# A change to a kernel

A Trainium2 kernel in raw Bass for eight cores. Each change is traced through the code before it is run; then its result is given, and at the end why.

## The inputs

From the reference program:

~~~python
kernel_name = 'mk_sandwich_d1_jaxref_2048_3e9a0f'
def setup_inputs(seed: int = 0):
    np.random.seed(seed)
    _w = jnp.asarray
    def _L0_attn_setup():
        import jax, jax.numpy as jnp
        import numpy as np
        B, T, D_MODEL = (4, 2048, 2048)
        NUM_HEADS, HEAD_SIZE = (16, 128)
        MODEL_SIZE = 2048
        key = jax.random.key(seed)
        ks = jax.random.split(key, 9)
        s = 0.02 / np.sqrt(D_MODEL)
        so = 0.02 / np.sqrt(NUM_HEADS * HEAD_SIZE)
        return {'query': jax.random.normal(ks[0], (B, T, D_MODEL), jnp.float32), 'w_q': jax.random.normal(ks[1], (D_MODEL, NUM_HEADS * HEAD_SIZE), jnp.float32) * s, 'b_q': jnp.zeros((NUM_HEADS * HEAD_SIZE,), jnp.float32), 'w_k': jax.random.normal(ks[2], (D_MODEL, NUM_HEADS * HEAD_SIZE), jnp.float32) * s, 'b_k': jnp.zeros((NUM_HEADS * HEAD_SIZE,), jnp.float32), 'w_v': jax.random.normal(ks[3], (D_MODEL, NUM_HEADS * HEAD_SIZE), jnp.float32) * s, 'b_v': jnp.zeros((NUM_HEADS * HEAD_SIZE,), jnp.float32), 'w_o': jax.random.normal(ks[4], (NUM_HEADS * HEAD_SIZE, MODEL_SIZE), jnp.float32) * so, 'b_o': jnp.zeros((MODEL_SIZE,), jnp.float32)}
    _L0_attn_in = _L0_attn_setup()
    def _L0_ffn_setup():
        import jax, jax.numpy as jnp
        import numpy as np
        ZERO_POINT = 128.0
        def _dequant(wq, scale):
            return (wq.astype(jnp.float32) - ZERO_POINT) * scale[:, None]
        key = jax.random.key(seed)
        ks = jax.random.split(key, 7)
        H, I = (2048, 8192)
        B, S = (2, 2048)
        hidden_state = jax.random.normal(ks[0], (B, S, H), dtype=jnp.float32)
        gate_w = jax.random.randint(ks[1], (I, H), 0, 256, dtype=jnp.int32)
        up_w = jax.random.randint(ks[2], (I, H), 0, 256, dtype=jnp.int32)
        down_w = jax.random.randint(ks[3], (H, I), 0, 256, dtype=jnp.int32)
        gate_scale = jax.random.uniform(ks[4], (I,), dtype=jnp.float32) * 0.02
        up_scale = jax.random.uniform(ks[5], (I,), dtype=jnp.float32) * 0.02
        down_scale = jax.random.uniform(ks[6], (H,), dtype=jnp.float32) * 0.02
        return {'hidden_state': hidden_state, 'gate_w': gate_w, 'gate_scale': gate_scale, 'up_w': up_w, 'up_scale': up_scale, 'down_w': down_w, 'down_scale': down_scale}
    _L0_ffn_in = _L0_ffn_setup()
    _d = {
        "L0_attn_query": _L0_attn_in["query"],
        "L0_attn_w_q": _L0_attn_in["w_q"],
        "L0_attn_b_q": _L0_attn_in["b_q"],
        "L0_attn_w_k": _L0_attn_in["w_k"],
        "L0_attn_b_k": _L0_attn_in["b_k"],
        "L0_attn_w_v": _L0_attn_in["w_v"],
        "L0_attn_b_v": _L0_attn_in["b_v"],
        "L0_attn_w_o": _L0_attn_in["w_o"],
        "L0_attn_b_o": _L0_attn_in["b_o"],
        "L0_ffn_gate_w": _L0_ffn_in["gate_w"],
        "L0_ffn_gate_scale": _L0_ffn_in["gate_scale"],
        "L0_ffn_up_w": _L0_ffn_in["up_w"],
        "L0_ffn_up_scale": _L0_ffn_in["up_scale"],
        "L0_ffn_down_w": _L0_ffn_in["down_w"],
        "L0_ffn_down_scale": _L0_ffn_in["down_scale"],
    }
    _x0 = _d["L0_attn_query"]
    _d["L0_attn_query"] = jax.random.normal(jax.random.fold_in(jax.random.key(seed), 1), (8, 4096, 2048), dtype=_x0.dtype)
    del _x0
    return _d
~~~

## The kernel

This version passes the check below. Parts that the changes do not touch are left out, as marked.

~~~python
import numpy as np
from contextlib import ExitStack
import concourse.bass as bass
import concourse.mybir as mybir
from concourse.bass_utils import run_bass_kernel_spmd
F32 = mybir.dt.float32
BF16 = mybir.dt.bfloat16
I32 = mybir.dt.int32
AF = mybir.ActivationFunctionType
ALU = mybir.AluOpType
AX = mybir.AxisListType
T = 4096
D = 2048
NH = 16
FF = 8192
NC = D // 128
NI = FF // 128
NG = T // 512
NT = T // 128
NS = NH * NG
EPS = 1e-5
QSCALE = float(1.0 / np.sqrt(128.0))
SHIFT = 35.0
NCONV = 384
NB = 8
LN_EXP = "natural_log_exp_and_others"
def units(s):
    return 2 * (s % NG) + 2 if 0 <= s < NS else 0
UBASE = [0]
for _s in range(NS):
    UBASE.append(UBASE[-1] + units(_s))
NU = UBASE[NS]
PACE = [(0, 2.3), (5, 3.32), (11, 4.35), (19, 5.35), (72, 10.3)]
PACE_END = [(0, 2.3), (5, 3.32), (11, 4.35), (19, 5.35), (28, 6.3), (40, 7.3), (54, 8.3),
            (72, 8.4)]
def begun(h, t):
    pace = PACE_END if h == NH - 1 else PACE
    for (t0, f0), (t1, f1) in zip(pace, pace[1:]):
        if t <= t1:
            return NG * h + f0 + (f1 - f0) * (t - t0) / (t1 - t0)
def filler_block(p):
    out = []
    if p == 0:
        for i in range(4):
            out += [("TR", i, 0), ("TR", i, 1)]
    kqv = [(k, p, dc) for k in "KQV" for dc in range(NC)] if p < NS else [("", p, 0)]
    for n, f in enumerate(kqv):
        if p >= 1:
            if n == 0:
                out.append(("RQ", p - 1))
            if n == 4 or p == NS:
                out.append(("SR", p - 1))
            if n == 6 or p == NS:
                out.append(("VT", p - 1))
            if n == 10 or p == NS:
                out.append(("MH", p - 1))
        if n == 20:
            out.append(("SK", p))
        if n == 28:
            out.append(("NK", p))
        if n == 32:
            out.append(("RK", p))
        if n == 36:
            out.append(("SQ", p))
        if n == 44:
            out.append(("NQ", p))
        if p < NS:
            out.append(f)
        if p < NG - 1 and n % 6 == 2:
            i = 4 * (p + 1) + n // 12
            out.append(("TR", i, n // 6 % 2))
    return out
def deal():
    line = []
    for p in range(NS + 1):
        blk = filler_block(p)
        line += [(p + 0.25 * k / len(blk) if p == NS else p + k / len(blk), f)
                 for k, f in enumerate(blk)]
    out = {-1: [[]]}
    early = set()
    due = []
    def put(sl, f):
        if f in early:
            return
        if f in due:
            due.remove(f)
        elif due and f[0] in ("VT", "L", "NQ", "NK", "TR"):
            early.add(due[0])
            sl.append(due.pop())
        sl.append(f)
        if f[0] in ("NK", "NQ"):
            due.append(("R" + f[0][1], f[1]))
# ... lines 93 to 96 left out
    cv = 0
    for s in range(NS):
        h, g = s // NG, s % NG
        n_slots = units(s)
        out[s] = []
        for n in range(n_slots):
            sl = []
            if n == 1 and s >= 1:
                put(sl, ("L", s - 1))
            goal = begun(h, g * g + g + n + 1)
            while at < len(line) and line[at][0] < goal:
                put(sl, line[at][1])
                at += 1
            if n == min(2, n_slots - 1) and s >= 1:
                sl.append(("OB", s - 1))
            u = UBASE[s] + n
            while cv < NCONV and u >= 46 and cv * 1092 < (u - 46) * NCONV:
                sl.append(("CV", cv))
                cv += 1
            out[s].append(sl)
    out[NS] = [[("L", NS - 1), ("OB", NS - 1)]]
    return out
SLOTS = deal()
STEPS = list(range(-1, NS + 1))
IN_ORDER = [f for s in STEPS for sl in SLOTS[s] for f in sl]
ITEM = {}
# ... lines 123 to 125 left out
MISC = {}
for _f in IN_ORDER:
    if _f[0] in ("VT", "L", "NQ", "NK", "TR"):
        MISC[_f] = len(MISC)
MISC_AT = {j: f for f, j in MISC.items()}
XBUF = [i % 3 if i < 27 else (i - 27) % 2 for i in range(NT)]
XUSE = [XBUF[:i].count(XBUF[i]) for i in range(NT)]
XPREV = [max([j for j in range(i) if XBUF[j] == XBUF[i]], default=None) for i in range(NT)]
def build():
    nc = bass.Bass("TRN2", target_bir_lowering=False)
    def dram(name, shape, dt, kind):
        return nc.dram_tensor(name, shape, dt, kind=kind).ap()
# ... lines 138 to 140 left out
    bq_h = dram("bq", [128, NH], F32, "ExternalInput")
    bk_h = dram("bk", [128, NH], F32, "ExternalInput")
    bv_h = dram("bv", [128, NH], F32, "ExternalInput")
# ... lines 144 to 147 left out
    gs_h = dram("gs", [128, NI], F32, "ExternalInput")
    us_h = dram("us", [128, NI], F32, "ExternalInput")
    ds_h = dram("ds", [D], F32, "ExternalInput")
# ... lines 151 to 157 left out
    def conv_ends(k):
        if k < 256:
            ic, r = k // 4, k % 4
            a, b = (wgi_h, wg_h) if r < 2 else (wui_h, wu_h)
            lo = 8 * (r % 2)
            return a[ic][:, lo:lo + 8, :], b[ic][:, lo:lo + 8, :], (8, 128)
        m = k - 256
        c, q, r = m // 32, (m // 2) % 16, m % 2
        return (wdi_h[c][q][:, 2 * r:2 * r + 2, :], wd_h[c][q][:, 2 * r:2 * r + 2, :],
                (2, 512))
    ctx = ExitStack()
    with ctx:
        E = ctx.enter_context
        base = [16512]
        def region(size):
            at = base[0]
            base[0] += size
            return at
        XT = region(131072)
        KV = region(20480)
        QB = region(3072)
        VB = region(2048)
        WB = region(16384)
        ST = region(12288)
        CV = region(4096)
        PB = region(6144)
        AC = region(4096)
        HL = region(2048)
        OR = region(2048)
        LR = region(2048)
        OB = region(2048)
        SQ = region(2048)
        def sb(name, free, dt, at):
            return nc.alloc_sbuf_tensor_at(name, [128] + list(free), dt, offset=at)
        def small(name, n, dt=F32):
            size = n * (2 if dt == BF16 else 4)
            return sb(name, [n], dt, region((size + 31) // 32 * 32))
# ... lines 195 to 208 left out
        ob = [sb(f"ob{i}", [512], BF16, OB + 1024 * i) for i in range(2)]
        sqq = sb("sqq", [512], BF16, SQ)
        sqk = sb("sqk", [512], BF16, SQ + 1024)
        xin = [sb(f"xin{i}", [D], F32, at) for i, at in
               enumerate((ST, ST + 8192, XT + 16384 * 7 + 8192))]
        xn_a = [sb(f"xn{i}", [D], BF16, XT + 16384 * 7 + 4096 * i) for i in range(2)]
        xn_b = sb("xnb", [D], BF16, KV + 8 * 1024)
        wo_t = sb("wo_t", [NH, D], BF16, XT)
        og = [sb(f"og{i}", [NH, 512], BF16, XT + 65536 + 16384 * i) for i in range(2)]
        bo_t = sb("bo_t", [D], F32, XT + 98304)
        xr = [sb(f"xr{i}", [D], F32, XT + 98304 + 8192 * (1 + i)) for i in range(2)]
        osb = [sb("osb0", [D], F32, XT + 98304 + 24576), sb("osb1", [D], F32, KV)]
        x1t = [sb(f"x1t{i}", [D], F32, KV + 8192 * (1 + i)) for i in range(2)]
# ... lines 222 to 227 left out
        ds_t = sb("ds_t", [D], F32, XT + 90112)
        wdp = [sb(f"wdp{i}", [4, 512], BF16, XT + 98304 + 4096 * i) for i in range(8)]
        dsb = [sb(f"dsb{i}", [D], F32, KV + 8192 * i) for i in range(4)]
        XB = [PB, KV + 32768]
# ... lines 232 to 235 left out
        FS = KV + 49152
        st4 = sb("st4", [4, 24], F32, FS)
        mv4 = sb("mv4", [4, 2], F32, FS + 512)
        lt4 = sb("lt4", [4], F32, FS + 544)
        rs4 = sb("rs4", [4], F32, FS + 576)
        nm4 = sb("nm4", [4], F32, FS + 608)
        ident = small("ident", 128, BF16)
        mask2 = small("mask2", 256, BF16)
        ones = small("ones", 128, BF16)
        ioi = sb("ioi", [128], I32, ST)
        ioj = sb("ioj", [128], I32, ST + 512)
        eps_t = small("eps_t", 1)
        zero_t = small("zero_t", 1)
        bq_t = small("bq_t", NH)
        bk_t = small("bk_t", NH)
        bv_t = small("bv_t", NH)
        gs_t = small("gs_t", NI)
        us_t = small("us_t", NI)
        st_t = small("st", 96)
        sc = small("sc", 25)
        def cell(n):
            return sc[:, n:n + 1]
# ... lines 258 to 263 left out
        ps_s = [E(nc.psum_tensor(f"ps_s{n}", [128, 1024], F32)) for n in range(2)]
        ps_o = E(nc.psum_tensor("ps_o", [128, 512], F32))
        ps_m = E(nc.psum_tensor("ps_m", [128, 512], F32))
        ps_r = [E(nc.psum_tensor(f"ps_r{n}", [128, 512], F32)) for n in range(2)]
# ... lines 268 to 272 left out
        def sem(name):
            return E(nc.semaphore(name))
        const = sem("const")
        io_rdy = sem("io_rdy")
        cst_ld = sem("cst_ld")
        pe_s, pe_pv, pe_it, pe_ms = sem("pe_s"), sem("pe_pv"), sem("pe_it"), sem("pe_ms")
        pe_w, pe_tr = sem("pe_w"), sem("pe_tr")
# ... lines 280 to 282 left out
        ac_rl, ac_rs, ac_xn, ac_cv = sem("ac_rl"), sem("ac_rs"), sem("ac_xn"), sem("ac_cv")
# ... lines 284 to 306 left out
        ds_ld = sem("ds_ld")
        xb_ld = [sem(f"xb_ld{n}") for n in range(2)]
        xs_ld = [sem(f"xs_ld{n}") for n in range(4)]
        out_st = [sem(f"out_st{n}") for n in range(4)]
        block = E(nc.Block())
        def xn_of(t):
            return xn_a[t % 2] if t < 28 else xn_b
        def wi_of(kind, p):
            return 3 * (p // NG) + "KQV".index(kind)
        def xs_slot(b, tt):
            if b < NB - 1:
                return 2 * (b % 2) + tt % 2
            return 2 * ((b + tt // 2) % 2) + tt % 2
        XS_USE = {}
# ... lines 321 to 324 left out
        def bset(k):
            return bank[0:4] if k % 2 == 0 else bank[4:8]
        @block.tensor
        def _(t):
            def score(u, s, n):
# ... lines 330 to 336 left out
                k0 = s - g
                def key(kt):
                    return kb[(k0 + kt // 4) % 10][:, kt % 4 * 128:kt % 4 * 128 + 128]
                if n < 2 * g:
# ... lines 341 to 365 left out
                def val(kt):
                    return vb[(k0 + kt // 4) % 10][:, kt % 4 * 128:kt % 4 * 128 + 128]
# ... lines 368 to 401 left out
            def filler(f):
                kind = f[0]
                if kind in "KQV":
                    _, p, dc = f
                    j = ITEM[f[:2]]
                    wi = wi_of(kind, p)
                    if dc == 0:
                        if j >= 2:
                            t.wait_ge(ac_ev, j - 1)
                        if p % NG == 0:
                            t.wait_ge(w_ld[wi % 4], 16 * (wi // 4 + 1))
                        if p < NG and kind == "K":
                            t.wait_ge(ac_tx, 4 * p + 4)
                            t.wait_ge(dv_ev, 4 * p + 4)
                    ins = t.matmul(ps_r[j % 2][:], lhsT=wb[wi % 4][:, dc, :],
                                   rhs=xT[p % NG][:, dc, :],
                                   start=(dc == 0), stop=(dc == NC - 1))
                    if dc == NC - 1:
                        ins.then_inc(pe_it, 1)
                elif kind == "TR":
                    _, i, half = f
                    t.wait_ge(ac_xn, i + 1)
                    misc_free(f)
                    for c in range(8):
                        lo = (8 * half + c) * 128
                        ins = t.transpose(ps_mb[:, 128 * c:128 * c + 128],
                                          xn_of(i)[:, lo:lo + 128], ident[:])
                    ins.then_inc(pe_ms, 1)
                elif kind == "VT":
                    q = f[1]
                    misc_free(f)
                    t.wait_ge(ac_ev, ITEM[("V", q)] + 1)
                    for c in range(4):
                        ins = t.transpose(ps_mb[:, 128 * c:128 * c + 128],
                                          vT[q % 2][:, 128 * c:128 * c + 128], ident[:])
                    ins.then_inc(pe_ms, 1)
                elif kind == "L":
                    misc_free(f)
                    t.wait_ge(dv_hl, f[1] + 1)
                    t.matmul(ps_m[:], lhsT=ones[:], rhs=hi_t[:], start=True, stop=False)
                    ins = t.matmul(ps_m[:], lhsT=ones[:], rhs=lo_t[:],
                                   start=False, stop=True)
                    ins.then_inc(pe_ms, 1)
                elif kind == "NK":
                    misc_free(f)
                    t.wait_ge(dv_sq, 2 * f[1] + 1)
                    ins = t.matmul(ps_m[:], lhsT=ones[:], rhs=sqk[:], start=True, stop=True)
                    ins.then_inc(pe_ms, 1)
                elif kind == "NQ":
                    misc_free(f)
                    t.wait_ge(dv_sq, 2 * f[1] + 2)
                    ins = t.matmul(ps_m[:], lhsT=ones[:], rhs=sqq[:], start=True, stop=True)
                    ins.then_inc(pe_ms, 1)
# ... lines 455 to 470 left out
            def o_tr(i):
                t.wait_ge(ac_x2, i + 1)
                for half in range(2):
                    r = 2 * i + half
                    if r >= 2:
                        t.wait_ge(ac_tr, r - 1)
                    for c in range(8):
                        lo = (8 * half + c) * 128
                        ins = t.transpose(ps_rb[half][:, 128 * c:128 * c + 128],
                                          xn2[i % 2][:, lo:lo + 128], ident[:])
                    ins.then_inc(pe_tr, 1)
# ... lines 482 to 498 left out
            for b in range(NB):
# ... lines 500 to 523 left out
                for c in range(4):
                    bk4 = bset(b + c + 1)
                    for icq in range(16):
                        di = (4 * b + c) * 16 + icq
                        t.wait_ge(wd_ld[di % 8], 16 * (di // 8 + 1))
                        for kk in range(4):
                            ic = 4 * icq + kk
                            if c == 0 and ic in (0, 62, 63):
                                t.wait_ge(dv_h, b * NI + max(ic + 1, 62))
                            for tt in range(4):
                                if ic == 0:
                                    if c == 1:
                                        t.wait_ge(dv_h, (b + 1) * NI)
                                    elif c >= 2:
                                        t.wait_ge(dv_d, 4 * (4 * b + c - 2) + tt + 1)
# ... lines 539 to 548 left out
        def _(a):
            def rstd(n, c, seen):
                a.wait_ge(dv_ag, seen)
                a.activation(out=rs_c[c], in_=mv[c][:, 1:2], func=AF.Ln, bias=eps_t[:],
                             scale=1.0).then_inc(ac_rl, 1)
                a.wait_ge(ac_rl, n)
                a.activation(out=rs_c[c], in_=rs_c[c], func=AF.Exp, bias=zero_t[:],
                             scale=-0.5).then_inc(ac_rs, 1)
            def ln_rstd(i):
                if i >= 2:
                    a.wait_ge(ac_xn, i - 1)
                rstd(i + 1, i % 2, i + 1)
            def ln_apply(i):
                a.wait_ge(dv_nm, i + 1)
                if 2 <= i < 28:
                    a.wait_ge(pe_ms, MISC[("TR", i - 2, 1)] + 1)
                elif i > 28:
                    a.wait_ge(pe_ms, MISC[("TR", i - 1, 1)] + 1)
                a.activation(out=xn_of(i)[:], in_=xin[XBUF[i]][:], func=AF.Identity,
                             bias=nm_c[i % 2], scale=rs_c[i % 2]).then_inc(ac_xn, 1)
            def exp(u, s, n):
                g = s % NG
                a.wait_ge(pe_s, u + 1)
                if u >= 3:
                    a.wait_ge(pe_pv, u - 2)
                    a.wait_ge(dv_l, u - 2)
                if n == 0:
                    a.wait_ge(dv_mh, s + 1)
                w = 256 if n == 2 * g + 1 else 1024
                a.activation(out=pb[u % 3][:, 0:w], in_=ps_s[u % 2][:, 0:w], func=AF.Exp,
                             bias=mh_c[s % 4], scale=1.0).then_inc(ac_exp, 1)
            def oraw_out(s):
                a.wait_ge(pe_pv, UBASE[s + 1])
                if s >= 1:
                    a.wait_ge(dv_ob, s)
                a.copy(out=oraw[:], in_=ps_o[:]).then_inc(ac_or, 1)
            def filler(f):
                kind = f[0]
                if kind == "TR":
                    _, i, half = f
                    if half == 0:
                        p, lo = i // 4, i % 4 * 128
                        a.wait_ge(pe_ms, MISC[f] + 1)
                        a.copy(out=xT[p][:, 0:8, lo:lo + 128],
                               in_=ps_mb.rearrange("p (c t) -> p c t", t=128)
                               ).then_inc(ac_tx, 1)
                    elif i + 1 < NT:
                        ln_rstd(i + 1)
                        ln_apply(i + 1)
                elif kind in "KQV":
                    if f[2] == NC - 1:
                        p = f[1]
                        h = p // NG
                        j = ITEM[f[:2]]
                        a.wait_ge(pe_it, j + 1)
                        src = ps_r[j % 2][:]
                        if kind == "Q":
                            if p >= 3:
                                a.wait_ge(dv_sq, 2 * (p - 3) + 2)
                            a.activation(out=qb[p % 3][:], in_=src, func=AF.Identity,
                                         bias=bq_t[:, h:h + 1], scale=QSCALE
# ... lines 610 to 618 left out
                elif kind == "VT":
                    q = f[1]
                    a.wait_ge(pe_ms, MISC[f] + 1)
                    a.copy(out=vb[q % 10][:], in_=ps_mb[:, 0:512]).then_inc(ac_vt, 1)
                elif kind == "SR":
# ... lines 624 to 630 left out
                elif kind == "L":
                    s = f[1]
                    a.wait_ge(pe_ms, MISC[f] + 1)
                    a.activation(out=lr[:], in_=ps_m[:], func=AF.Ln, bias=zero_t[:],
                                 scale=1.0).then_inc(ac_ln, 1)
# ... lines 636 to 641 left out
                    if k >= 2:
                        a.wait_ge(c_st[0], 16 * (k // 2))
                    a.activation(out=cvt[0][:], in_=stg[k % 3][:], func=AF.Copy,
                                 bias=-128.0, scale=1.0).then_inc(ac_cv, 1)
            a.preload_act_table_set(LN_EXP)
            a.wait_ge(const, 1)
            ln_rstd(0)
            ln_apply(0)
            for s in STEPS:
                for n, sl in enumerate(SLOTS[s]):
                    if 0 <= s < NS:
                        u = UBASE[s] + n
                        if n == 0 and s >= 1:
                            oraw_out(s - 1)
# ... lines 656 to 665 left out
            def o_norm(i):
                if i >= 1:
                    a.wait_ge(ac_on, i)
                rstd(NT + 2 * i + 1, 2, NT + 2 * i + 1)
                a.wait_ge(dv_nm, NT + 2 * i + 1)
                a.activation(out=osb[i % 2][:], in_=osb[i % 2][:], func=AF.Identity,
                             bias=nm_c[2], scale=rs_c[2]).then_inc(ac_on, 1)
            def x_norm(i):
                if i >= 1:
                    a.wait_ge(ac_x2, i)
                rstd(NT + 2 * i + 2, 3, NT + 2 * i + 2)
                a.wait_ge(dv_nm, NT + 2 * i + 2)
                if i >= 2:
                    a.wait_ge(pe_tr, 2 * i - 2)
                a.activation(out=xn2[i % 2][:], in_=x1t[i % 2][:], func=AF.Identity,
                             bias=nm_c[3], scale=rs_c[3]).then_inc(ac_x2, 1)
            def x_take(i):
                if i >= 2:
                    a.wait_ge(x2_st[i % 2], 16 * (i // 2))
                for half in range(2):
                    a.wait_ge(pe_tr, 2 * i + half + 1)
                    a.copy(out=x2t[i % 2][:, 1024 * half:1024 * half + 1024],
                           in_=ps_rb[half]).then_inc(ac_tr, 1)
# ... lines 689 to 693 left out
            def block_rstd(b):
                a.preload_act_table_set(LN_EXP)
                a.wait_ge(dv_a4, 4 * b + 4)
                if b >= 1:
                    a.wait_ge(ac_ap, 4 * b)
                a.activation(out=lt4[:], in_=mv4[:, :, 1], func=AF.Ln, bias=eps_t[:],
                             scale=1.0).then_inc(ac_rl, 1)
                a.wait_ge(ac_rl, 3 * NT + b + 1)
                a.activation(out=rs4[:], in_=lt4[:], func=AF.Exp, bias=zero_t[:],
                             scale=-0.5).then_inc(ac_r4, 1)
                a.preload_act_table(AF.Silu)
            def block_norm(b, tt):
                a.wait_ge(dv_n4, b + 1)
                a.activation(out=dsb[tt][:], in_=dsb[tt][:], func=AF.Identity,
                             bias=nm4[:, tt:tt + 1], scale=rs4[:, tt:tt + 1]
                             ).then_inc(ac_ap, 1)
# ... lines 710 to 731 left out
        def _(v):
            def ln_stats(i):
                v.wait_ge(x_ld[XBUF[i]], 16 * (XUSE[i] + 1))
                if i >= 2:
                    v.wait_ge(dv_nm, i - 1)
                for c in range(4):
                    ins = v.bn_stats(out=stats[i % 2][:, 6 * c:6 * c + 6],
                                     in_=xin[XBUF[i]][:, 512 * c:512 * c + 512])
                ins.then_inc(dv_st, 1)
                v.wait_ge(dv_st, i + 1)
                v.bn_aggr(out=mv[i % 2], in_=stats[i % 2]).then_inc(dv_ag, 1)
            def nmr(n, c):
                v.wait_ge(ac_rs, n)
                v.scalar_tensor_tensor(out=nm_c[c], in0=mv[c][:, 0:1], scalar=-1.0,
                                       in1=rs_c[c], op0=ALU.mult, op1=ALU.mult
                                       ).then_inc(dv_nm, 1)
            def row_sum(u, s, n):
# ... lines 749 to 777 left out
                else:
                    v.wait_ge(dv_mk, 2 * s + 2)
                    v.wait_ge(dv_l, u)
                    v.tensor_tensor(out=acc[:, 256:512], in0=acc[:, 256:512],
                                    in1=p[:, 0:256], op=ALU.add).then_inc(dv_l, 1)
            def row_fold(s):
                v.wait_ge(dv_l, UBASE[s + 1])
                v.tensor_tensor(out=acc[:, 0:512], in0=acc[:, 0:512],
                                in1=acc[:, 512:1024], op=ALU.add).then_inc(dv_t, 1)
                v.wait_ge(dv_t, 3 * s + 2)
                if s >= 1:
                    v.wait_ge(pe_ms, MISC[("L", s - 1)] + 1)
                v.tensor_copy(out=hi_t[:], in_=acc[:, 0:512]).then_inc(dv_t, 1)
                v.wait_ge(dv_t, 3 * s + 3)
                v.tensor_tensor(out=lo_t[:], in0=acc[:, 0:512], in1=hi_t[:],
                                op=ALU.subtract).then_inc(dv_hl, 1)
            def mask(u, s, n):
                p = pb[u % 3]
                v.wait_ge(ac_exp, u + 1)
                if n == 2 * (s % NG):
                    v.tensor_tensor(out=p[:, 512:768], in0=p[:, 512:768], in1=mask2[:],
                                    op=ALU.mult)
                v.tensor_tensor(out=p[:, 0:128], in0=p[:, 0:128], in1=mask2[:, 0:128],
                                op=ALU.mult).then_inc(dv_mk, 1)
            def bound(q):
                v.wait_ge(ac_sq, q + 1)
                v.tensor_scalar(out=mh_c[q % 4], in0=bb_c, scalar1=-1.01, scalar2=SHIFT,
                                op0=ALU.mult, op1=ALU.add).then_inc(dv_mh, 1)
            def o_out(s):
                v.wait_ge(ac_lr, s + 1)
                v.wait_ge(ac_or, s + 1)
                if s >= 2:
                    v.wait_ge(o_st[s % 2], 16 * (s // 2))
                v.tensor_tensor(out=ob[s % 2][:], in0=oraw[:], in1=lr[:], op=ALU.mult
                                ).then_inc(dv_ob, 1)
            def filler(f):
                kind = f[0]
                if kind == "TR":
                    _, i, half = f
                    if half == 0:
                        if i + 1 < NT:
                            ln_stats(i + 1)
                    else:
                        p, lo = i // 4, i % 4 * 128
                        v.wait_ge(pe_ms, MISC[f] + 1)
                        v.tensor_copy(out=xT[p][:, 8:16, lo:lo + 128],
                                      in_=ps_mb.rearrange("p (c t) -> p c t", t=128)
                                      ).then_inc(dv_ev, 1)
                        if i + 1 < NT:
                            nmr(i + 2, (i + 1) % 2)
                elif kind == "SK":
                    p = f[1]
                    v.wait_ge(ac_ev, ITEM[("K", p)] + 1)
                    if p >= 1:
                        v.wait_ge(pe_ms, MISC[("NK", p - 1)] + 1)
                    v.tensor_tensor(out=sqk[:], in0=kb[p % 10][:], in1=kb[p % 10][:],
                                    op=ALU.mult).then_inc(dv_sq, 1)
                elif kind == "SQ":
                    p = f[1]
                    v.wait_ge(ac_ev, ITEM[("Q", p)] + 1)
                    if p >= 1:
                        v.wait_ge(pe_ms, MISC[("NQ", p - 1)] + 1)
                    v.tensor_tensor(out=sqq[:], in0=qb[p % 3][:], in1=qb[p % 3][:],
                                    op=ALU.mult).then_inc(dv_sq, 1)
                elif kind == "RK":
                    p = f[1]
                    v.wait_ge(pe_ms, MISC[("NK", p)] + 1)
                    if p >= 1:
                        v.wait_ge(dv_pr, p)
# ... lines 847 to 854 left out
                elif kind == "RQ":
                    p = f[1]
                    v.wait_ge(pe_ms, MISC[("NQ", p)] + 1)
                    v.tensor_reduce(out=nq_c, in_=ps_m[:], axis=AX.X, op=ALU.max
                                    ).then_inc(dv_nq, 1)
# ... lines 860 to 877 left out
            v.memset(eps_t[:], EPS)
            v.memset(zero_t[:], 0.0)
            v.memset(ones[:], 1.0)
            v.wait_ge(io_rdy, 1)
            v.tensor_tensor(out=ident[:], in0=ioj[:], in1=ioi[:], op=ALU.is_equal)
            v.tensor_tensor(out=mask2[:, 0:128], in0=ioj[:], in1=ioi[:], op=ALU.is_ge)
            v.tensor_tensor(out=mask2[:, 128:256], in0=ioj[:], in1=ioi[:], op=ALU.is_ge)
            v.wait_ge(cst_ld, 80)
            v.tensor_scalar(out=bq_t[:], in0=bq_t[:], scalar1=QSCALE, scalar2=None,
                            op0=ALU.mult, op1=ALU.bypass).then_inc(const, 1)
            ln_stats(0)
            nmr(1, 0)
            for s in STEPS:
                for n, sl in enumerate(SLOTS[s]):
                    if 0 <= s < NS:
                        u = UBASE[s] + n
                        row_sum(u, s, n)
                        if n + 1 < units(s):
                            if n + 1 >= 2 * (s % NG):
                                mask(u + 1, s, n + 1)
                        else:
                            if s + 1 < NS and (s + 1) % NG == 0:
                                mask(u + 1, s + 1, 0)
                            row_fold(s)
                    for f in sl:
                        filler(f)
                if s == -1:
                    mask(0, 0, 0)
            def o_evac(i, n):
                w = 4 * i + n
                v.wait_ge(pe_w, w + 1)
                if n == 0 and i >= 1:
                    v.wait_ge(dv_ag, NT + 2 * i - 1)
# ... lines 911 to 923 left out
            def x1_add(i):
                v.wait_ge(ac_on, i + 1)
                v.wait_ge(xr_ld[i % 2], 16 * (i // 2 + 1))
                if i >= 2:
                    v.wait_ge(x1_st[i % 2], 16 * (i // 2))
                    v.wait_ge(ac_x2, i - 1)
                v.tensor_tensor(out=x1t[i % 2][:], in0=osb[i % 2][:], in1=xr[i % 2][:],
                                op=ALU.add).then_inc(dv_x1, 1)
            def x1_stats(i):
                v.wait_ge(dv_x1, i + 1)
                if i >= 1:
                    v.wait_ge(dv_nm, NT + 2 * i)
                for c in range(4):
                    ins = v.bn_stats(out=stats[3][:, 6 * c:6 * c + 6],
                                     in_=x1t[i % 2][:, 512 * c:512 * c + 512])
                ins.then_inc(dv_st, 1)
                v.wait_ge(dv_st, NT + 2 * i + 2)
                v.bn_aggr(out=mv[3], in_=stats[3]).then_inc(dv_ag, 1)
# ... lines 942 to 974 left out
            def block_nm(b):
                v.wait_ge(ac_r4, b + 1)
                v.scalar_tensor_tensor(out=nm4[:], in0=mv4[:, :, 0], scalar=-1.0,
                                       in1=rs4[:], op0=ALU.mult, op1=ALU.mult
                                       ).then_inc(dv_n4, 1)
            def block_add(b, tt):
                sl = xs_slot(b, tt)
                buf = xs[sl // 2][sl % 2]
                v.wait_ge(ac_ap, 4 * b + tt + 1)
                v.wait_ge(xs_ld[sl], 16 * XS_USE[(b, tt)])
                v.tensor_tensor(out=buf[:], in0=dsb[tt][:], in1=buf[:], op=ALU.add
                                ).then_inc(dv_xa, 1)
# ... lines 987 to 1011 left out
        def _(g):
            def w_load(wi):
                g.dma_start(out=wb[wi % 4][:], in_=w_h[wi % 3][wi // 3]
                            ).then_inc(w_ld[wi % 4], 16)
            def og_load(gi):
                s = NS - NG + gi
                if gi < 2:
                    g.wait_ge(pe_it, ITEM[("V", NS - 4 + gi)] + 1)
                g.wait_ge(o_st[s % 2], 16 * (s // 2 + 1))
                g.dma_start(out=og[gi % 2][:],
                            in_=o_h.rearrange("h p t -> p h t")[:, :, 512 * gi:512 * gi + 512]
                            ).then_inc(og_ld[gi % 2], 16)
            def dead_group(p):
                j = p - (NS - NG)
                if j != 4 and j != 5 and j != 7:
                    g.wait_ge(pe_it, ITEM[("V", p)] + 1)
                if j < 4:
                    g.dma_start(out=wo_t[:, 4 * j:4 * j + 4, :],
                                in_=wo_h.rearrange("h p n -> p h n")[:, 4 * j:4 * j + 4, :]
                                ).then_inc(wo_ld, 16)
                elif j == 6:
                    g.dma_start(out=bo_t[:], in_=bo_h.partition_broadcast(128)
                                ).then_inc(bo_ld, 16)
            g.iota(ioj[:], pattern=[[1, 128]], base=0, channel_multiplier=0)
            g.iota(ioi[:], pattern=[[0, 128]], base=0, channel_multiplier=1
                   ).then_inc(io_rdy, 1)
            for wi in range(4):
                if wi >= 1:
                    g.wait_ge(ac_xn, (0, 2, 4, 8)[wi])
                w_load(wi)
            for s in STEPS:
                for sl in SLOTS[s]:
                    for f in sl:
                        if f[0] in "KQV" and f[2] == NC - 1 and f[1] % NG == NG - 1:
                            wi = wi_of(f[0], f[1]) + 4
                            if wi < 3 * NH:
                                g.wait_ge(pe_it, ITEM[f[:2]] + 1)
                                w_load(wi)
                        if f[0] == "V" and f[2] == NC - 1 and f[1] >= NS - NG:
                            dead_group(f[1])
# ... lines 1052 to 1060 left out
            for gi in range(2, NG):
                g.wait_ge(pe_w, 16 * (gi - 1))
                og_load(gi)
            def xb_load(b):
                for n in range(2):
                    g.wait_ge(x2_st[n], 16 * (2 * b + 2))
                g.dma_start(out=xb[b % 2][:],
                            in_=x2_h[4 * b:4 * b + 4].rearrange("i p c t -> p i c t")
                            ).then_inc(xb_ld[b % 2], 16)
            def xs_load(b, tt):
                sl = xs_slot(b, tt)
                g.dma_start(out=xs[sl // 2][sl % 2][:], in_=x1_h[4 * b + tt]
                            ).then_inc(xs_ld[sl], 16)
            def out_store(b, tt):
                sl = xs_slot(b, tt)
                i = 4 * b + tt
                g.wait_ge(dv_xa, i + 1)
                g.dma_start(out=out_h[128 * i:128 * i + 128, :], in_=xs[sl // 2][sl % 2][:]
                            ).then_inc(out_st[sl], 16)
            def out_done(b, tt):
                g.wait_ge(out_st[xs_slot(b, tt)], 16 * XS_USE[(b, tt)])
            xb_load(0)
            for n in range(2):
                g.wait_ge(c_st[n], 16 * (NCONV // 2))
            for n in range(2):
                g.wait_ge(x2_st[n], 16 * (NT // 2))
            xb_load(1)
            for n in range(2):
                g.wait_ge(x1_st[n], 16 * (NT // 2))
            for b in range(NB):
                g.wait_ge(pe_u, (b + 1) * NI)
                xs_load(b, 0)
                xs_load(b, 1)
# ... lines 1094 to 1111 left out
                    for tt in range(4):
                        out_store(b, tt)
            for tt in range(4):
                out_done(NB - 1, tt)
        @block.sync
        def _(q):
            for dst, src in ((bq_t, bq_h), (bk_t, bk_h), (bv_t, bv_h), (gs_t, gs_h),
                             (us_t, us_h)):
                q.dma_start(out=dst[:], in_=src).then_inc(cst_ld, 16)
            q.wait_ge(const, 1)
            for i in range(NT):
                if XPREV[i] is not None:
                    q.wait_ge(ac_xn, XPREV[i] + 1)
                q.dma_start(out=xin[XBUF[i]][:], in_=x_h[128 * i:128 * i + 128, :]
                            ).then_inc(x_ld[XBUF[i]], 16)
            def converted(k):
                if k % 2 == 0:
                    q.wait_ge(ac_cv, k // 2 + 1)
                else:
                    q.wait_ge(dv_cv, k // 2 + 1)
            def c_load(k):
                src, dst, shape = conv_ends(k)
                q.dma_start(out=stg[k % 3][:].rearrange("p (a b) -> p a b", b=shape[1]),
                            in_=src).then_inc(c_ld[k % 3], 16)
            def c_store(k):
                src, dst, shape = conv_ends(k)
                q.dma_start(out=dst,
                            in_=cvt[k % 2][:].rearrange("p (a b) -> p a b", b=shape[1])
                            ).then_inc(c_st[k % 2], 16)
            q.wait_ge(ac_xn, NT)
            for k in range(3):
                c_load(k)
# ... lines 1144 to 1148 left out
            def xr_load(i):
                if i < 2:
                    q.wait_ge(pe_it, ITEM[("V", NS - 2 + i)] + 1)
                else:
                    q.wait_ge(dv_x1, i - 1)
                q.dma_start(out=xr[i % 2][:], in_=x_h[128 * i:128 * i + 128, :]
                            ).then_inc(xr_ld[i % 2], 16)
            def x1_store(i):
                q.wait_ge(dv_x1, i + 1)
                q.dma_start(out=x1_h[i], in_=x1t[i % 2][:]).then_inc(x1_st[i % 2], 16)
            def x2_store(i):
                q.wait_ge(ac_tr, 2 * i + 2)
                q.dma_start(out=x2_h[i].rearrange("p c t -> p (c t)"), in_=x2t[i % 2][:]
                            ).then_inc(x2_st[i % 2], 16)
            def wgu_load(gi):
                k, m = gi // 2, gi % 2
                if gi >= 6:
                    q.wait_ge(pe_g if m == 0 else pe_u, k - 2)
                q.dma_start(out=wgu[gi % 6][:], in_=(wg_h if m == 0 else wu_h)[k % NI]
                            ).then_inc(wgu_ld[gi % 6], 16)
            def wd_load(di):
                if di >= 8:
                    q.wait_ge(pe_d, di - 7)
                q.dma_start(out=wdp[di % 8][:], in_=wd_h[di // 16 % 4][di % 16]
                            ).then_inc(wd_ld[di % 8], 16)
            xr_load(0)
            xr_load(1)
            for i in range(NT):
                x1_store(i)
                if i + 2 < NT:
                    xr_load(i + 2)
                if i >= 2:
                    x2_store(i - 2)
                if i == 28:
                    for n in range(2):
                        q.wait_ge(c_st[n], 16 * (NCONV // 2))
                    q.wait_ge(pe_w, 112)
                    for gi in range(6):
                        wgu_load(gi)
            q.wait_ge(pe_w, 4 * NT)
            q.dma_start(out=ds_t[:], in_=ds_h.partition_broadcast(128)).then_inc(ds_ld, 16)
            wgu_load(6)
            wgu_load(7)
            x2_store(30)
            wgu_load(8)
            wgu_load(9)
            x2_store(31)
            for di in range(8):
                wd_load(di)
            for b in range(NB):
                for j in range(2 * NI):
                    gi = 2 * NI * b + j + 6
                    if 10 <= gi < 2 * NI * NB:
                        wgu_load(gi)
                for j in range(64):
                    di = 64 * b + j + 8
                    if di < 64 * NB:
                        wd_load(di)
    return nc
# ... lines 1208 to 1213 left out
    def f32(z):
        return np.asarray(z, dtype=np.float32)
    def heads(z):
        return np.ascontiguousarray(f32(z).reshape(NC, 128, NH, 128).transpose(2, 1, 0, 3))
    def cols(z, n):
        return np.ascontiguousarray(f32(z).reshape(n, 128).T)
    def gate(z):
        return np.ascontiguousarray(
            np.asarray(z).reshape(NI, 128, NC, 128).transpose(0, 3, 2, 1))
# ... lines 1223 to 1241 left out
def kernel(**inputs):
    in_maps = _prep_inputs(**inputs)
    nc = build()
    res = run_bass_kernel_spmd(nc, in_maps, core_ids=list(range(8)))
    return np.stack([np.asarray(r["out"]) for r in res.results], axis=0)
~~~

## The check

Each version is built for the chip and then run in the instruction-level simulator with its race detector on. The run must end, and the outputs must be finite and agree with the reference within bounds. A version can fail by a data race, a semaphore race, a deadlock, NaN or inf, wrong values, a read of memory that it has not written, or a refusal by the build. The simulator fills memory that was never written with NaN and refuses most reads of bytes that still belong to an earlier tile.

## Change 1, to the kernel above

~~~diff
--- before.py
+++ after.py
@@ -30,9 +30,9 @@
 for _s in range(NS):
     UBASE.append(UBASE[-1] + units(_s))
 NU = UBASE[NS]
-PACE = [(0, 2.3), (5, 3.32), (11, 4.35), (19, 5.35), (72, 10.3)]
-PACE_END = [(0, 2.3), (5, 3.32), (11, 4.35), (19, 5.35), (28, 6.3), (40, 7.3), (54, 8.3),
-            (72, 8.4)]
+PACE = [(0, 2.15), (2, 2.75), (5, 3.32), (11, 4.35), (19, 5.35), (72, 10.15)]
+PACE_END = [(0, 2.15), (2, 2.75), (5, 3.32), (11, 4.35), (19, 5.35), (28, 6.3), (40, 7.3),
+            (54, 8.3), (56, 8.31), (72, 8.9)]
 def begun(h, t):
     pace = PACE_END if h == NH - 1 else PACE
     for (t0, f0), (t1, f1) in zip(pace, pace[1:]):
@@ -50,19 +50,17 @@
                 out.append(("RQ", p - 1))
             if n == 4 or p == NS:
                 out.append(("SR", p - 1))
-            if n == 6 or p == NS:
+            if n == 8 or p == NS:
                 out.append(("VT", p - 1))
             if n == 10 or p == NS:
                 out.append(("MH", p - 1))
-        if n == 20:
+        if n == 17:
             out.append(("SK", p))
-        if n == 28:
+        if n == 30:
             out.append(("NK", p))
-        if n == 32:
-            out.append(("RK", p))
-        if n == 36:
-            out.append(("SQ", p))
-        if n == 44:
+        if n == 33:
+            out += [("RK", p), ("SQ", p)]
+        if n == 47:
             out.append(("NQ", p))
         if p < NS:
             out.append(f)
@@ -76,6 +74,17 @@
         blk = filler_block(p)
         line += [(p + 0.25 * k / len(blk) if p == NS else p + k / len(blk), f)
                  for k, f in enumerate(blk)]
+    for s in range(NS):
+        h, g = (s + 1) // NG, (s + 1) % NG
+        if s + 1 == NS:
+            break
+        lo = begun(h, g * g + g + (g > 0))
+        hi = begun(h, g * g + g + units(s + 1))
+        c = min(k + z for k in range(int(lo) - 1, int(lo) + 3) for z in (0.365, 0.76)
+                if k + z > lo)
+        assert c < hi
+        line += [(c, ("L", s)), (min(c + 0.25, hi - 0.001), ("OB", s))]
+    line.sort(key=lambda e: e[0])
     out = {-1: [[]]}
     early = set()
     due = []
@@ -101,16 +110,12 @@
         out[s] = []
         for n in range(n_slots):
             sl = []
-            if n == 1 and s >= 1:
-                put(sl, ("L", s - 1))
             goal = begun(h, g * g + g + n + 1)
             while at < len(line) and line[at][0] < goal:
                 put(sl, line[at][1])
                 at += 1
-            if n == min(2, n_slots - 1) and s >= 1:
-                sl.append(("OB", s - 1))
             u = UBASE[s] + n
-            while cv < NCONV and u >= 46 and cv * 1092 < (u - 46) * NCONV:
+            while cv < NCONV and u >= 46 and cv * 1040 < (u - 46) * NCONV:
                 sl.append(("CV", cv))
                 cv += 1
             out[s].append(sl)
@@ -212,7 +217,7 @@
         xin = [sb(f"xin{i}", [D], F32, at) for i, at in
                enumerate((ST, ST + 8192, XT + 16384 * 7 + 8192))]
         xn_a = [sb(f"xn{i}", [D], BF16, XT + 16384 * 7 + 4096 * i) for i in range(2)]
-        xn_b = sb("xnb", [D], BF16, KV + 8 * 1024)
+        xn_b = [sb("xnb0", [D], BF16, KV + 8 * 1024), sb("xnb1", [D], BF16, WB + 3 * 4096)]
         wo_t = sb("wo_t", [NH, D], BF16, XT)
         og = [sb(f"og{i}", [NH, 512], BF16, XT + 65536 + 16384 * i) for i in range(2)]
         bo_t = sb("bo_t", [D], F32, XT + 98304)
@@ -242,8 +247,8 @@
         ident = small("ident", 128, BF16)
         mask2 = small("mask2", 256, BF16)
         ones = small("ones", 128, BF16)
-        ioi = sb("ioi", [128], I32, ST)
-        ioj = sb("ioj", [128], I32, ST + 512)
+        ioi = sb("ioi", [128], I32, PB)
+        ioj = sb("ioj", [128], I32, PB + 512)
         eps_t = small("eps_t", 1)
         zero_t = small("zero_t", 1)
         bq_t = small("bq_t", NH)
@@ -310,7 +315,7 @@
         out_st = [sem(f"out_st{n}") for n in range(4)]
         block = E(nc.Block())
         def xn_of(t):
-            return xn_a[t % 2] if t < 28 else xn_b
+            return xn_a[t % 2] if t < 28 else xn_b[t % 2]
         def wi_of(kind, p):
             return 3 * (p // NG) + "KQV".index(kind)
         def xs_slot(b, tt):
@@ -560,10 +565,8 @@
                 rstd(i + 1, i % 2, i + 1)
             def ln_apply(i):
                 a.wait_ge(dv_nm, i + 1)
-                if 2 <= i < 28:
+                if i >= 2:
                     a.wait_ge(pe_ms, MISC[("TR", i - 2, 1)] + 1)
-                elif i > 28:
-                    a.wait_ge(pe_ms, MISC[("TR", i - 1, 1)] + 1)
                 a.activation(out=xn_of(i)[:], in_=xin[XBUF[i]][:], func=AF.Identity,
                              bias=nm_c[i % 2], scale=rs_c[i % 2]).then_inc(ac_xn, 1)
             def exp(u, s, n):
@@ -592,14 +595,16 @@
                         a.copy(out=xT[p][:, 0:8, lo:lo + 128],
                                in_=ps_mb.rearrange("p (c t) -> p c t", t=128)
                                ).then_inc(ac_tx, 1)
-                    elif i + 1 < NT:
-                        ln_rstd(i + 1)
-                        ln_apply(i + 1)
+                    elif i + 2 < NT:
+                        ln_rstd(i + 2)
+                        ln_apply(i + 2)
                 elif kind in "KQV":
                     if f[2] == NC - 1:
                         p = f[1]
                         h = p // NG
                         j = ITEM[f[:2]]
+                        if j == 0:
+                            a.wait_ge(const, 2)
                         a.wait_ge(pe_it, j + 1)
                         src = ps_r[j % 2][:]
                         if kind == "Q":
@@ -645,8 +650,9 @@
                                  bias=-128.0, scale=1.0).then_inc(ac_cv, 1)
             a.preload_act_table_set(LN_EXP)
             a.wait_ge(const, 1)
-            ln_rstd(0)
-            ln_apply(0)
+            for i in range(2):
+                ln_rstd(i)
+                ln_apply(i)
             for s in STEPS:
                 for n, sl in enumerate(SLOTS[s]):
                     if 0 <= s < NS:
@@ -815,16 +821,16 @@
                 if kind == "TR":
                     _, i, half = f
                     if half == 0:
-                        if i + 1 < NT:
-                            ln_stats(i + 1)
+                        if i + 2 < NT:
+                            ln_stats(i + 2)
                     else:
                         p, lo = i // 4, i % 4 * 128
                         v.wait_ge(pe_ms, MISC[f] + 1)
                         v.tensor_copy(out=xT[p][:, 8:16, lo:lo + 128],
                                       in_=ps_mb.rearrange("p (c t) -> p c t", t=128)
                                       ).then_inc(dv_ev, 1)
-                        if i + 1 < NT:
-                            nmr(i + 2, (i + 1) % 2)
+                        if i + 2 < NT:
+                            nmr(i + 3, i % 2)
                 elif kind == "SK":
                     p = f[1]
                     v.wait_ge(ac_ev, ITEM[("K", p)] + 1)
@@ -881,12 +887,15 @@
             v.wait_ge(io_rdy, 1)
             v.tensor_tensor(out=ident[:], in0=ioj[:], in1=ioi[:], op=ALU.is_equal)
             v.tensor_tensor(out=mask2[:, 0:128], in0=ioj[:], in1=ioi[:], op=ALU.is_ge)
-            v.tensor_tensor(out=mask2[:, 128:256], in0=ioj[:], in1=ioi[:], op=ALU.is_ge)
+            v.tensor_tensor(out=mask2[:, 128:256], in0=ioj[:], in1=ioi[:], op=ALU.is_ge
+                            ).then_inc(const, 1)
+            ln_stats(0)
+            ln_stats(1)
+            nmr(1, 0)
+            nmr(2, 1)
             v.wait_ge(cst_ld, 80)
             v.tensor_scalar(out=bq_t[:], in0=bq_t[:], scalar1=QSCALE, scalar2=None,
                             op0=ALU.mult, op1=ALU.bypass).then_inc(const, 1)
-            ln_stats(0)
-            nmr(1, 0)
             for s in STEPS:
                 for n, sl in enumerate(SLOTS[s]):
                     if 0 <= s < NS:
@@ -896,9 +905,9 @@
                             if n + 1 >= 2 * (s % NG):
                                 mask(u + 1, s, n + 1)
                         else:
+                            row_fold(s)
                             if s + 1 < NS and (s + 1) % NG == 0:
                                 mask(u + 1, s + 1, 0)
-                            row_fold(s)
                     for f in sl:
                         filler(f)
                 if s == -1:
@@ -1036,8 +1045,10 @@
             g.iota(ioi[:], pattern=[[0, 128]], base=0, channel_multiplier=1
                    ).then_inc(io_rdy, 1)
             for wi in range(4):
-                if wi >= 1:
-                    g.wait_ge(ac_xn, (0, 2, 4, 8)[wi])
+                if wi == 3:
+                    g.wait_ge(pe_ms, MISC[("TR", NT - 1, 1)] + 1)
+                elif wi >= 1:
+                    g.wait_ge(ac_xn, 2 * wi)
                 w_load(wi)
             for s in STEPS:
                 for sl in SLOTS[s]:
@@ -1080,6 +1091,8 @@
             def out_done(b, tt):
                 g.wait_ge(out_st[xs_slot(b, tt)], 16 * XS_USE[(b, tt)])
             xb_load(0)
+            g.wait_ge(pe_w, 4 * NT)
+            g.dma_start(out=ds_t[:], in_=ds_h.partition_broadcast(128)).then_inc(ds_ld, 16)
             for n in range(2):
                 g.wait_ge(c_st[n], 16 * (NCONV // 2))
             for n in range(2):
@@ -1115,11 +1128,11 @@
                 out_done(NB - 1, tt)
         @block.sync
         def _(q):
-            for dst, src in ((bq_t, bq_h), (bk_t, bk_h), (bv_t, bv_h), (gs_t, gs_h),
-                             (us_t, us_h)):
-                q.dma_start(out=dst[:], in_=src).then_inc(cst_ld, 16)
-            q.wait_ge(const, 1)
             for i in range(NT):
+                if i == 2:
+                    for dst, src in ((bq_t, bq_h), (bk_t, bk_h), (bv_t, bv_h), (gs_t, gs_h),
+                                     (us_t, us_h)):
+                        q.dma_start(out=dst[:], in_=src).then_inc(cst_ld, 16)
                 if XPREV[i] is not None:
                     q.wait_ge(ac_xn, XPREV[i] + 1)
                 q.dma_start(out=xin[XBUF[i]][:], in_=x_h[128 * i:128 * i + 128, :]
@@ -1174,6 +1187,9 @@
             xr_load(0)
             xr_load(1)
             for i in range(NT):
+                if i == NT - 1:
+                    wgu_load(6)
+                    wgu_load(7)
                 x1_store(i)
                 if i + 2 < NT:
                     xr_load(i + 2)
@@ -1185,20 +1201,18 @@
                     q.wait_ge(pe_w, 112)
                     for gi in range(6):
                         wgu_load(gi)
-            q.wait_ge(pe_w, 4 * NT)
-            q.dma_start(out=ds_t[:], in_=ds_h.partition_broadcast(128)).then_inc(ds_ld, 16)
-            wgu_load(6)
-            wgu_load(7)
-            x2_store(30)
             wgu_load(8)
             wgu_load(9)
+            x2_store(30)
+            wgu_load(10)
+            wgu_load(11)
             x2_store(31)
             for di in range(8):
                 wd_load(di)
             for b in range(NB):
                 for j in range(2 * NI):
                     gi = 2 * NI * b + j + 6
-                    if 10 <= gi < 2 * NI * NB:
+                    if 12 <= gi < 2 * NI * NB:
                         wgu_load(gi)
                 for j in range(64):
                     di = 64 * b + j + 8
~~~

### Trace

1. The diff, hunk by hunk.
 - `PACE`, `PACE_END`: the slot pacing changes.
 - `filler_block`: VT, SK, NK, RK, SQ and NQ move.
 - `deal`: L and OB become entries of `line`, which is sorted. CV pacing moves from 1092 to 1040.
 - `xn_b` becomes two buffers: KV + 8192 and WB + 12288.
 - `ioi`, `ioj` move from ST to PB.
 - `xn_of`, `ln_apply` and the TR branches of ACT and DVE run two tiles ahead instead of one.
 - `const` is counted to 2, and ACT waits for 2 at item 0.
 - `row_fold` precedes the next head's `mask`.
 - GpSimd: `w_load(3)` waits for the last transpose on `pe_ms`. The `ds_t` load comes here.
 - Sync: constant loads go after x tile 1, and `wgu_load` and `x2_store` are reordered.

2. L placement. For s = 2, `(s+1)` gives h = 0, g = 3. `lo = begun(0, 13)` = 4.35 + 2/8 = 4.6, so c = 4.76. `hi = begun(0, 20)` = 5.35 + 4.8/53 = 5.44. L(2) sits at 4.76 and OB(2) at 5.01. At a head start, s = 7: lo = 10.15, c = 10.365, hi = 8 + 2.75 = 10.75. For g = 7 in the last head: lo = begun(15, 57) = 128.35, c = 128.365, hi = 128.9. `assert c < hi` holds in these cases. L(s) always follows `row_fold(s)`, because it lies in segment s + 1 and the fold closes segment s.

3. Do `ioi`/`ioj` in PB collide with a probability tile or an x load? x tiles 0 and 1 load into ST at once, and ST no longer holds the iotas. The DVE reads of PB end with the third compare, whose `.then_inc(const, 1)` gives const = 1. ACT passes `a.wait_ge(const, 1)` before any `exp` can write there. Closed.

4. The start-up order. Sync issues x0, x1, then five constant loads, then x2. DVE: `ln_stats(0)`, `ln_stats(1)` (dv_ag = 2), `nmr(1, 0)` waits ac_rs 1, `nmr(2, 1)` waits ac_rs 2. ACT: `ln_rstd(0)` needs dv_ag 1, `ln_apply(0)` needs dv_nm 1, then the same for tile 1 with 2. No cycle. DVE then waits cst_ld 80 and brings const to 2. Item 0 waits `a.wait_ge(const, 2)`, so `bk_t` and the scaled `bq_t` are ready before the first projection eviction.

5. Two tiles ahead, middle trip i = 10. DVE at TR(10, 0): `ln_stats(12)` waits dv_nm ≥ 11, so mv[0] is free of tile 10. ACT at TR(10, 1): `ln_rstd(12)` waits ac_xn ≥ 11, so rs_c[0] is free, and calls `rstd(13, 0, 13)`. DVE `nmr(13, 0)` waits ac_rs 13. `ln_apply(12)` waits for TR(10, 1), the last reader of xn_a[0]. Last trip: TR(29) makes tile 31. The counts agree.

6. x buffers at the switch. Tile 29 uses buffer 0, previous tile 27, so its load waits ac_xn 28. `ln_apply(27)` comes at TR(25, 1), and `ln_stats(29)` at TR(27, 0). That order works. xin[2] lies in the upper half of xT[7], last used by tile 26. DVE writes that half after TR(28, 1), whose transposes waited ac_xn 29. Safe.

7. `xn_b[1]` is wb[3] (WB + 3 · 4096). Tiles 29 and 31 use it, and the last reader is TR(31, 1). The new wait is `g.wait_ge(pe_ms, MISC[("TR", NT - 1, 1)] + 1)` before `w_load(3)`, so the weights cannot overwrite tile 31. The bytes are guarded. What does GpSimd withhold meanwhile?

8. The wait stands in `for wi in range(4)`, ahead of GpSimd's `for s in STEPS` loop. Everything in that loop waits until TR(31, 1) has run. Formerly wi = 3 waited only ac_xn 8. TR(31, 1) is emitted in block p = 6 at n = 44. That block has 48 items, 9 others and 8 TRs, 65 in all, and the entry has index about 60, so its place is about 6.92.

9. Where is the attention output stored? `o_out(s)` writes `ob[s % 2]`, and for s ≥ 2 waits `v.wait_ge(o_st[s % 2], 16 * (s // 2))`. The increment of o_st is not among the printed lines, so its queue has to be placed.
 - Sync: its printed prologue is x loads, and the load of tile 31 waits ac_xn 30, followed by `q.wait_ge(ac_xn, NT)`. A store behind those would have blocked the version before the change in the same way, and that version passes.
 - ACT: the six unprinted lines between Ln and `if k >= 2` have to hold the reciprocal into `lr` and the start of the CV branch.
 - GpSimd: lines 1052 to 1060 lie directly after `dead_group`, inside or just after the slot loop, and `og_load`, which waits on o_st, is also there.
 So the store belongs to GpSimd's slot loop by elimination. The line itself is left out.

10. Trace with that. OB(0) and OB(1) write ob[0] and ob[1] without waiting on o_st. OB(2), at 5.01, needs o_st[0] ≥ 16, the store of s = 0. That store sits in GpSimd's loop behind the wait for TR(31, 1). DVE executes in program order, so it stops at OB(2).

11. Can TR(31, 1) still run? It needs `t.wait_ge(ac_xn, 32)`. ACT's `ln_apply(31)` needs dv_nm 32, from DVE's `nmr` in TR(29, 1), in block 6 near 6.5. DVE stands at 5.01. So dv_nm never reaches 32, TR(31, 1) never issues, GpSimd never leaves `w_load(3)`, and the store of s = 0 is never issued. The circle is DVE → GpSimd → PE → ACT → DVE. Before the change, ac_xn 8 came from block 1's transposes at the latest, ahead of OB(2).

12. Remaining places. `ds_t` on GpSimd waits pe_w 128, the same threshold as before. `wgu_load(6)` now precedes `x1_store(31)` and waits pe_g 1. `x_take(31)` waits for x2_store(29), which follows it. PE's order there is left out, so this stays undecided. `row_fold` before `mask` changes only DVE order, and its inputs are already counted in dv_l.

13. Weighing: the lookahead buffers and semaphore counts hold. The moved wait for `w_load(3)` puts GpSimd's whole slot loop behind the last transpose, while DVE needs an output store from that loop at OB(2), well before. If the store is on GpSimd, as elimination indicates, the cycle occurs on every schedule. The doubt is the unprinted line. Forecast: a deadlock.

Verdict before the run: it deadlocks (chance of passing: 14 in 100).

### Result

The version deadlocked.

~~~text
DeadlockException: Deadlock detected!
simulate(): machine quiescent with 5 timeline(s) still parked — deadlock:
  Core 0: DVE waits for PL, PL waits for PE, PE waits for DVE.
  Core 0: DVE is stuck at I-57801 (EventSemaphore, just before kernel.py:817): o_st0 (Sem166) is 0 and must be >= 16. PL I-70042 (DMACopy, kernel.py:1066) would add 16, but comes 3 instructions after I-70039, where PL is stuck; 63 more instructions would add to it.
  Core 0: PL is stuck at I-70039 (EventSemaphore, just before kernel.py:1023): pe_ms (Sem106) is 68 and must be >= 88. PE I-1156 (Matmult, kernel.py:432) would add 1, but comes 8 instructions after I-1148, where PE is stuck; 507 more instructions would add to it.
  Core 0: PE is stuck at I-1148 (EventSemaphore, just before kernel.py:432): dv_ev (Sem133) is 24 and must be >= 25. DVE I-57818 (TensorCopy, kernel.py:829) would add 1, but comes 17 instructions after I-57801, where DVE is stuck; 7 more instructions would add to it.
  Core 0: ACT is stuck at I-47238 (EventSemaphore, just before kernel.py:557): dv_ag (Sem131) is 26 and must be >= 27. DVE I-57810 (BNStatsAggregate, kernel.py:748) would add 1, but comes 9 instructions after I-57801, where DVE is stuck; 69 more instructions would add to it.
  Core 0: SP is stuck at I-70649 (EventSemaphore, just before kernel.py:1138): ac_xn (Sem122) is 26 and must be >= 28. ACT I-47244 (Activation, kernel.py:570) would add 1, but comes 6 instructions after I-47238, where ACT is stuck; 5 more instructions would add to it.
~~~

## Trying a fix

Steps 8 to 11 found this circle. DVE, in `o_out(2)`, needs `o_st0` at 16. PL's increment stands behind `w_load(3)`, which needs `pe_ms` 88, the last transpose. PE has 68 and needs `dv_ev` 25 from DVE. The wait belongs at TR(31, 1) inside the slot loop.

~~~diff
--- before.py
+++ after.py
@@ -1045,8 +1045,6 @@
             g.iota(ioi[:], pattern=[[0, 128]], base=0, channel_multiplier=1
                    ).then_inc(io_rdy, 1)
-            for wi in range(4):
-                if wi == 3:
-                    g.wait_ge(pe_ms, MISC[("TR", NT - 1, 1)] + 1)
-                elif wi >= 1:
+            for wi in range(3):
+                if wi >= 1:
                     g.wait_ge(ac_xn, 2 * wi)
                 w_load(wi)
@@ -1054,4 +1052,7 @@
                 for sl in SLOTS[s]:
                     for f in sl:
+                        if f == ("TR", NT - 1, 1):
+                            g.wait_ge(pe_ms, MISC[f] + 1)
+                            w_load(3)
                         if f[0] in "KQV" and f[2] == NC - 1 and f[1] % NG == NG - 1:
                             wi = wi_of(f[0], f[1]) + 4
~~~

PL now issues the early output stores before it waits for TR(31, 1), so OB(2) can proceed. The wait still covers the last read of `xn_b[1]`, and `w_load(3)` comes before K of group 8 needs it and before `w_load(4)`. The remaining risk is later: `wgu_load(6)` waits for `pe_g` ahead of `x2_store(29)`, and PE's order there is left out. That order probably fits, since PE needs neither store for its first gate group. Chance of passing: 77 in 100.

The patched version passed the check.

The run confirms the cure in the simulator: the slot loop now issues early stores before the wait for TR(31, 1), and no second fault showed. The patched version was not run on a chip. The guard on `xn_b[1]` stays; only the place of `w_load(3)` and its wait in GpSimd's stream differs from change 1, which had already given up the early start of that load. The forecast guessed at PE's left-out order for `wgu_load(6)`; the pass shows only that this order completes there. The other hunks were not tested alone.

## Why change 1 failed

The deciding rule comes from the code and the message: each engine's instruction stream stops at an unmet wait, so a wait placed before a loop withholds every store in it. Before the change `w_load(3)` waited only for ac_xn 8, an early count. A chip would hang too (not run): the Trainium skill's page "Debugging Trainium Hangs" lists an unsatisfiable set of semaphore waits as a cause of hangs.

The trace in hindsight. The trace's forecast of a deadlock was right, by the real cause. Steps 8 to 11 decided it; the o_st increment was placed on GpSimd by elimination, since its line is left out, and the message confirms it.

Step 11's "ACT's `ln_apply(31)` needs dv_nm 32" is a true link, but the run stopped earlier, at dv_ev 24 and dv_ag 26. Its circle "DVE → GpSimd → PE → ACT → DVE" is made of dependences that hold; the engines parked on a shorter one, in which PE waits for DVE directly, through dv_ev, and ACT is outside.

Step 12's doubt over `wgu_load(6)` is settled for the simulator by the patched version, which keeps that order.

To carry over. When a wait is moved ahead of an engine's main loop, list what that engine issues in the loop and check that the awaited event does not itself need one of those operations, here an output store that frees a buffer two steps later.
